# A change to a kernel

A Trainium2 kernel in raw Bass. Each change is traced through the code before it is run; then its result is given, and at the end why.

## The inputs

From the reference program:

~~~python
kernel_name = 'mk_recurrent_d1_jaxref_r4_507147'
_drawn_inputs = setup_inputs
def setup_inputs(seed: int=0):
    np.random.seed(seed)
    _w = jnp.asarray
    def _L0_attn_setup():
        import jax, jax.numpy as jnp
        import numpy as np
        import math
        NUM_RFS = 256
        DIM = 256
        OUT_DIM = 256
        B, S = (4, 512)
        def _rfs(xw, ab, AB, gs):
            dot_products = jnp.einsum('...d,rd->...r', xw, ab[:, None] * gs)
            correction = (0.5 * jnp.sum(xw * xw, axis=-1))[..., None] * (ab * ab)
            return 1.0 / math.sqrt(NUM_RFS) * AB * jnp.exp(dot_products - correction)
        key = jax.random.key(seed)
        k1, k2, k3, k4 = jax.random.split(key, 4)
        x = jax.random.normal(k1, (B, S, DIM), dtype=jnp.float32) * 0.03
        input_weights = jax.random.normal(k2, (OUT_DIM, DIM), dtype=jnp.float32) * 0.03
        xis = jax.random.uniform(k3, (NUM_RFS,), dtype=jnp.float32) * 0.5
        proj_matrix = jax.random.normal(k4, (NUM_RFS, DIM), dtype=jnp.float32)
        return {'x': x, 'input_weights': input_weights, 'xis': xis, 'proj_matrix': proj_matrix}
    _L0_attn_in = _L0_attn_setup()
    def _L0_ffn_setup():
        import jax, jax.numpy as jnp
        import numpy as np
        D_IN, D_HID = (256, 1024)
        def _ternary(key, shape):
            return jax.random.randint(key, shape, -1, 2).astype(jnp.float32)
        def _tlin(x, w, s):
            return jnp.einsum('bsi,oi->bso', x, w) * s
        key = jax.random.key(seed)
        ks = jax.random.split(key, 12)
        inv = lambda fan: 1.0 / np.sqrt(fan).astype(np.float32)
        return {'x': jax.random.normal(ks[0], (4, 512, D_IN), dtype=jnp.float32), 'w1_w': _ternary(ks[1], (D_HID, D_IN)), 'w1_s': jax.random.uniform(ks[2], (D_HID,), dtype=jnp.float32) * inv(D_IN), 'w2_w': _ternary(ks[3], (D_HID, D_IN)), 'w2_s': jax.random.uniform(ks[4], (D_HID,), dtype=jnp.float32) * inv(D_IN), 'h1_w': _ternary(ks[5], (D_HID, D_HID)), 'h1_s': jax.random.uniform(ks[6], (D_HID,), dtype=jnp.float32) * inv(D_HID), 'h2_w': _ternary(ks[7], (D_HID, D_HID)), 'h2_s': jax.random.uniform(ks[8], (D_HID,), dtype=jnp.float32) * inv(D_HID), 'w3_w': _ternary(ks[9], (D_IN, D_HID)), 'w3_s': jax.random.uniform(ks[10], (D_IN,), dtype=jnp.float32) * inv(D_HID)}
    _L0_ffn_in = _L0_ffn_setup()
    _d = {'L0_attn_x': _L0_attn_in['x'], 'L0_attn_input_weights': _L0_attn_in['input_weights'], 'L0_attn_xis': _L0_attn_in['xis'], 'L0_attn_proj_matrix': _L0_attn_in['proj_matrix'], 'L0_ffn_w1_w': _L0_ffn_in['w1_w'], 'L0_ffn_w1_s': _L0_ffn_in['w1_s'], 'L0_ffn_w2_w': _L0_ffn_in['w2_w'], 'L0_ffn_w2_s': _L0_ffn_in['w2_s'], 'L0_ffn_h1_w': _L0_ffn_in['h1_w'], 'L0_ffn_h1_s': _L0_ffn_in['h1_s'], 'L0_ffn_h2_w': _L0_ffn_in['h2_w'], 'L0_ffn_h2_s': _L0_ffn_in['h2_s'], 'L0_ffn_w3_w': _L0_ffn_in['w3_w'], 'L0_ffn_w3_s': _L0_ffn_in['w3_s']}
    _x0 = _d['L0_attn_x']
    _d['L0_attn_x'] = jax.random.normal(jax.random.fold_in(jax.random.key(seed), 1), (8, 1024, 256), dtype=_x0.dtype)
    del _x0
    return _d
def setup_inputs(seed=0):
    import zlib
    import numpy as np
    out = dict(_drawn_inputs(seed))
    spreads = {}
    factors = {}
    for name, (base, spread) in spreads.items():
        noise = np.random.default_rng([zlib.crc32(name.encode()), seed]).standard_normal(out[name].shape)
        drawn = base * np.exp(spread * noise) if base else spread * noise
        out[name] = jnp.asarray(drawn.astype(out[name].dtype))
    for name, factor in factors.items():
        out[name] = (out[name] * factor).astype(out[name].dtype)
    return out
~~~

## The kernel

This version passes the check below. Parts that the changes do not touch are left out, as marked.

~~~python
from contextlib import ExitStack
import concourse.bass as bass
from concourse import mybir
P = 128
D = 256
H = 1024
R = 256
T = 512
NB = T // P
KD = D // P
KH = H // P
Q = KH // 2
# ... lines 13 to 18 left out
BF16 = mybir.dt.bfloat16
I32 = mybir.dt.int32
PIECES = ["A11", "A21", "A12", "A22", "S2", "S3", "S4", "S1"]
# ... lines 22 to 28 stand in the diff
LOOKS = WEIGHTS // P // LOOK
LOOKS_A_TILE = 7
WARM = 14
POWER_X = 2.0 ** 18
POWER = [2.0 ** 17, 2.0 ** 12, 2.0 ** 9]
GATE_MAX, SQUARE_MAX, LEAST = 1.0 / 16.0, 1.0 / 32.0, 2.0 ** -9
# ... lines 35 to 43 stand in the diff
           (5, 3): (11,), (6, 2): (12,), (6, 3): (13,)}
ROWS0_AT = {(0, 3, 2): (0,), (0, 3, 3): (1,), (0, 4, 2): (2, 3), (0, 4, 3): (4, 5), (0, 5, 2): (6, 7), (0, 5, 3): (8, 9),
# ... lines 46 to 57 stand in the diff
    def wait_ge(self, sem, value):
        if self.seen.get(id(sem), 0) < value:
            self.seen[id(sem)] = value
            self.engine.wait_ge(sem, value)
def homes(tiles):
    at = dict(b11=2, b21=3, b12=4, b22=5, v=1, t1=0, t2=6)
    out = []
    for _ in range(tiles):
        l0 = dict(at, t3=at["b12"], t4=at["t2"])
        own = {"b11": at["v"], "b12": at["b11"], "b22": at["t1"], "b21": at["b21"]}
        at = dict(own, v=at["t2"], t1=at["b12"], t2=at["b22"])
        l1 = dict(at, t3=at["b12"], t4=at["t2"])
        last = {"b11": at["v"], "b12": at["b11"], "b22": at["t1"], "b21": at["b21"]}
        out.append((l0, l1, last))
        at = dict(b11=at["b12"], b21=at["b22"], b12=at["t2"], b22=last["b11"], v=last["b22"], t1=last["b12"], t2=last["b21"])
    return out
def build(nc, x, win, proj, cols_in, w3s_in, wT, out):
    NH = x.shape[0] // T
    NT = NH // 2
    END = NT - 1
    with ExitStack() as ctx:
# ... lines 79 to 101 left out
        with ExitStack() as first:
# ... lines 103 to 114 left out
            ring = [sf(f"ring{i}", [P, T], F32R) for i in range(RING)]
            quad = [sf(f"quad{i}", [P, Q, T]) for i in range(7)]
# ... lines 117 to 123 left out
            wsum = sf("wsum", [P, 3, SEVEN * P], F32R)
# ... lines 125 to 147 left out
        blocks = [wT[n].rearrange("(j k p) (i c) -> j i k p c", j=2, p=P, i=2) for n in ("h1", "h2")]
        four = [wT[n].rearrange("(j k p) (i c) -> k p j i c", j=2, p=P, i=2) for n in ("h1", "h2")]
        at = homes(NT)
        side = quad[6][:, :, :].rearrange("p a b -> p (a b)")
# ... lines 152 to 156 left out
        wt = quad[5][:, 0, :].rearrange("p (a b) -> p a b", a=KD)
        wide = s2[:, :, :, :].rearrange("p a b d -> p (a b d)").rearrange("p (n c) -> p n c", n=Q)
        fold = [wide, quad[1][:, :, :], quad[0][:, :, :]] + [early[:, 4 * i:4 * i + 4, :] for i in range(2)]
        def scale_col(layer, m):
            return cols_s[:, 8 * layer + m:8 * layer + m + 1]
# ... lines 162 to 169 left out
        def y_of(h):
            v = quad[at[h // 2][2]["b12"]][:, 2 * (h % 2):2 * (h % 2) + 2, :]
            return v.rearrange("p a b -> p (a b)").rearrange("p (b d) -> p b d", b=NB)
        def y_rows(h, i):
            return quad[at[h // 2][2]["b12"]][:, 2 * (h % 2) + i, :]
        def seven_places(t, p):
# ... lines 176 to 181 stand in the diff
        d_x0 = [sem(f"d_x0{i}") for i in range(2)]
        d_x = [sem(f"d_x{j}") for j in range(2)]
        d_cols, d_pj, d_wi, d_w3s, d_w3, d_res, d_out = (sem(n) for n in ("d_cols", "d_pj", "d_wi", "d_w3s", "d_w3", "d_res", "d_out"))
        d_w12 = [[sem(f"d_w12{n}{i}") for i in range(len(W12))] for n in range(2)]
        d_ring = [sem(f"d_ring{i}") for i in range(RING)]
# ... lines 187 to 199 left out
        own_amp, own_exp, own_made, silu, feat, mixed = (sem(n) for n in ("own_amp", "own_exp", "own_made", "silu", "feat", "mixed"))
        hi, last_hi, p1_kept, u2_kept, u3_kept = (sem(n) for n in ("hi", "last_hi", "p1_kept", "u2_kept", "u3_kept"))
        gelu = {n: sem("gelu_" + n) for n in ("b11", "b22", "b12", "b21")}
        seven_kept, silu_y, look_step = sem("seven_kept"), sem("silu_y"), sem("look_step")
        g1_kept, g2_kept, g3_kept, g_silu0, g_silu1, t_hi = (sem(n) for n in ("g1_kept", "g2_kept", "g3_kept", "g_silu0", "g_silu1", "t_hi"))
        stat, xn, norm, rows_lo, turned_f, g3_moved = (sem(n) for n in ("stat", "xn", "norm", "rows_lo", "turned_f", "g3_moved"))
        own_vec = sem("own_vec")
        gated, dot_sum, lo, last_lo, block_sum = (sem(n) for n in ("gated", "dot_sum", "lo", "last_lo", "block_sum"))
        c_sum = {n: sem("c_" + n) for n in ("b11", "b22", "b12")}
        proj_sum, row_sum, seven_sum, scaled_y, end_y, end_out = (sem(n) for n in ("proj_sum", "row_sum", "seven_sum", "scaled_y", "end_y", "end_out"))
        odd_count, flag_set = sem("odd_count"), sem("flag_set")
        g_c11, g_c22, g_c12, t_lo = sem("g_c11"), sem("g_c22"), sem("g_c12"), sem("t_lo")
        wsum_made = sem("wsum_made")
        const, folded, pool_y, pool_out, pool_end = (sem(n) for n in ("const", "folded", "pool_y", "pool_out", "pool_end"))
# ... lines 214 to 231 left out
            return (2 * t + L) * 8 + 2 * i + g + 1
        def n_gate(h, m):
            t, j = h // 2, h % 2
# ... lines 235 to 246 stand in the diff
            return (4 * t + n) * NB + b + 1
        def n_rows_hi(h):
            return 2 * h + 1 if h < 2 else h + 2
# ... lines 250 to 255 left out
        def n_y(h):
            return h ^ 1 if h < NH - 2 else NH - 2
# ... lines 258 to 263 left out
        ring_count = [0] * RING
        fed = []
        for n in range(len(pieces)):
            if comes_raw(n):
                fed.append((d_first[n], 16) if n < RAW else (d_first[n // 2 % 12], 48))
            else:
                ring_count[n % RING] += 16
                fed.append((d_ring[n % RING], ring_count[n % RING]))
# ... lines 272 to 281 left out
        ORDER = [("b11", 0, 0), ("b22", 1, 1), ("b12", 1, 0), ("b21", 0, 1)]
        ORDER_END = [("b22", 1, 1), ("b12", 1, 0), ("b11", 0, 0), ("b21", 0, 1)]
        LAST = {"b11": 0, "b22": 1, "b12": 2, "b21": 3}
        def order_of(t):
            return ORDER if t < END else ORDER_END
        def last_slot(t, name):
            use = {"b11": 2, "b22": t % 2, "b12": (t + 1) % 2}
            return use[name] if name != "b21" else use[order_of(t)[0][0]]
        def place_of(t, name):
            return [v for v, _, _ in order_of(t)].index(name)
        def step_of(t, n):
            return (2 * t + n // KH, n % KH) if t == 0 else (2 * t + n // EIGHT, SEVEN + n % EIGHT)
        def before(t, n):
            pairs = PAIRS if t else PAIRS0
# ... lines 296 to 299 left out
        def general_sync(e, on):
# ... lines 301 to 308 left out
            for dst, name in ((gw1, "w1"), (gw2, "w2"), (gh[0], "h1"), (gh[1], "h2"), (gw3, "w3")):
# ... lines 310 to 325 left out
        def _(e):
# ... lines 327 to 346 left out
            def feed(n):
# ... lines 348 to 355 left out
                if n >= RING:
                    on.wait_ge(*used(n - RING))
                e.dma_start(ring[n % RING][:, :].bitcast(F32), hs[L][k][:, PIECES.index(name), :]).then_inc(d_ring[n % RING], 16)
# ... lines 359 to 361 left out
            def load_res(h):
                if n_y(h):
                    on.wait_ge(d_out, 16 * n_y(h))
                e.dma_start(res[:, :, :], x_h[h]).then_inc(d_res, 16)
            def store_y(h):
                if h < NH - 2:
                    on.wait_ge(pool_out, NB * (n_y(h) + 1))
# ... lines 369 to 371 left out
            def store_s(h):
                on.wait_ge(mixed, 2 * h + 2)
# ... lines 374 to 381 left out
            for t in range(NT):
                h0, h1 = 2 * t, 2 * t + 1
# ... lines 384 to 389 left out
                else:
# ... lines 391 to 393 left out
                    else:
                        on.wait_ge(seven_mm, 7 * t)
                        e.dma_start(xin[0][:, :, :], x_h[h0]).then_inc(d_x[0], 16)
# ... lines 397 to 450 left out
        def _(e):
# ... lines 452 to 474 left out
            def feed_raw(n):
# ... lines 476 to 479 left out
                if n >= RING:
                    on.wait_ge(*used(n - RING))
                e.dma_start(ring[n % RING][:, :], blocks[L][p // 2, p % 2, k]).then_inc(fed[n][0], 16)
# ... lines 483 to 490 left out
            def rows_in(h):
                j = h % 2
                on.wait_ge(d_zout[j], 64 * (h // 2))
                on.wait_ge(gate_mm, 2 * n_step(h // 2 - 1, 2 * KH - 1 if h < 4 else 2 * EIGHT - 1))
# ... lines 495 to 498 left out
            def gate_y(h):
                on.wait_ge(silu_y, n_y(h) + 1)
                on.wait_ge(mixed, 2 * h + 2)
                for b in range(NB):
                    e.tensor_tensor(y_of(h)[:, b, :], y_of(h)[:, b, :], s[h % 2][:, b, :], ALU.mult).then_inc(pool_y, 1)
            def add_y(h):
                on.wait_ge(pool_y, NB * (n_y(h) + 1))
                on.wait_ge(d_res, 16 * (n_y(h) + 1))
                for b in range(NB):
                    e.tensor_tensor(res[:, b, :], res[:, b, :], y_of(h)[:, b, :], ALU.add).then_inc(pool_out, 1)
# ... lines 509 to 512 left out
            def sums_of_gate(part):
                a11, a12, a21, a22 = (w[:, i, 0:SEVEN * P] for w in (w2, w1) for i in range(KD))
                if part == 0:
# ... lines 516 to 518 left out
                    on.wait_ge(gate_mm, 2 * n_step(0, 2 * KH - 1))
# ... lines 520 to 566 left out
            for t in range(NT):
                h0, h1 = 2 * t, 2 * t + 1
# ... lines 569 to 645 left out
        def _(e):
# ... lines 647 to 666 left out
            def gate_banks_free(t, n, i):
                was = before(t, n)
                if was is not None:
                    on.wait_ge((silu, gated)[i], (n_step(t, was), n_gate(*step_of(t, was)))[i])
                elif t:
                    on.wait_ge((g_c12, g_silu0)[n], n_seven(t, i))
            def gate_step(t, n, g):
                h, m = step_of(t, n)
                pair = (PAIRS if t else PAIRS0)[n]
# ... lines 676 to 690 left out
            def first_free(t, bank):
# ... lines 692 to 695 left out
                else:
                    on.wait_ge(scaled_y, 2 * n_y(2 * t - 1 - (bank < 2)) + 1 + bank % 2)
            def gate_seven(t, turn, lows):
                on.wait_ge(wsum_made, 4)
                for h in (2 * t, 2 * t + 1):
                    on.wait_ge(rows_hi, n_rows_hi(h))
                    on.wait_ge(rows_lo, n_rows_lo(h))
                T_hi, T_lo = slots_hi[(t - 1) % 2], slots_lo[(t - 1) % 2]
                for p, n, g, begun in [(p, n, (lows, 1 - lows)[g], g) for g in range(2) for p, n in turn]:
                    cols_p = slice(p * P, (p + 1) * P)
                    done = n_seven(t, p)
                    bank = OTHER_BANK[p] if n in (1, 3, 6) else FIRST_BANK[p]
                    if begun:
# ... lines 709 to 716 stand in the diff
                    elif n == 3:
                        on.wait_ge(g_c11, done)
                    elif n == 4:
                        on.wait_ge(g2_kept, done)
                    elif n == 5:
                        on.wait_ge((g3_kept, g3_moved)[p % 2], n_third(t, p))
                    else:
                        on.wait_ge(g_c22, done)
                    weights = (w2[:, 0, cols_p], w2[:, 1, cols_p], w1[:, 0, cols_p], wsum[:, 0, cols_p], wsum[:, 1, cols_p],
                               w1[:, 1, cols_p], wsum[:, 2, cols_p])[n]
                    x_, T_ = (xT_lo, T_lo) if g else (xT_hi, T_hi)
                    moving = (x_[0][:, 0, :], x_[0][:, 1, :], T_[:, 1, :], T_[:, 0, :], T_[:, 2, :], T_[:, 3, :], x_[1][:, 1, :])[n]
                    mm = e.matmul(ps[:, bank, :], short(weights) if g else weights, moving, start=n in (0, 1, 3) and not begun,
                                  stop=n in (1, 5, 6) and begun == 1, skip_group_check=True)
                    if begun:
                        mm.then_inc(strassen_mm, 1)
            def dots(h, banks):
                j = h % 2
                for r in range(KD):
                    on.wait_ge(turned_f, 2 * h + 2)
                    on.wait_ge((silu, gated)[r], 2 * KH - 2 + (0 if h == 0 else 2))
# ... lines 738 to 740 left out
            def mix(t, h, banks):
                j = h % 2
                on.wait_ge(feat, n_feat(h))
                on.wait_ge(own_made, KD)
                for b in range(NB):
# ... lines 746 to 755 stand in the diff
                    if b % 2:
                        mm.then_inc(mix_mm, 1)
            def bank_free(t, L, w, m):
                if w == 0 and L == 0:
# ... lines 760 to 770 stand in the diff
                    on.wait_ge(p1_kept, n_block(t, L, m))
                elif w == 3:
                    on.wait_ge(c_sum["b11"], n_block(t, L, m))
                elif w == 4:
                    on.wait_ge(u2_kept, n_block(t, L, m))
                elif w == 5:
                    on.wait_ge(c_sum["b22"], n_block(t, L, m))
                else:
                    on.wait_ge(u3_kept, n_block(t, L, m))
            def product(t, L, w):
                slot = (t + L + w) % 2
                first, last = FAST[w][1] in ("b11", "b21", "t1"), w in (1, 5, 6)
                on.wait_ge(hi, n_split(t, L, w, 1))
                for m, g in [(m, g) for two, parts in ((0, (0, 1)), (2, (1, 0))) for g in parts for m in (two, two + 1)]:
# ... lines 785 to 789 left out
                    for k in range(Q):
                        n = n_used(t, L, w, 0) // (Q - 1) * Q + k
                        on.wait_ge(*fed[n])
                        weights = ring[n % RING][:, m * P:(m + 1) * P]
# ... lines 794 to 800 left out
            def seven(t, i):
                A, B, E = (ps[:, bank, :] for bank in (4, 5, 6))
                h0 = 2 * t + 2
                if i == 0:
                    on.wait_ge(turned_f, 2 * h0 + 2)
# ... lines 806 to 830 left out
            def down(t):
                begun = set()
                dot = 0
                for n, (name, j, kq) in enumerate(order_of(t)):
# ... lines 835 to 838 left out
                    for b, g in [(b, g) for two in (0, 2) for g in range(2) for b in (two, two + 1)]:
# ... lines 840 to 843 left out
                        elif not last and col == 0:
                            if bank < Q:
                                on.wait_ge(gelu["b21"], n_block(t, 1, bank))
# ... lines 847 to 869 left out
            for t in range(NT):
                h0, h1 = 2 * t, 2 * t + 1
# ... lines 872 to 892 left out
                    gate_step(t, m, m % 2)
                for i, turn in enumerate(ROUNDS if t else ()):
                    gate_seven(t, turn, i % 2)
# ... lines 896 to 908 stand in the diff
                down(t)
            on.wait_ge(flag_set, 1)
# ... lines 911 to 930 left out
        def _(e):
# ... lines 932 to 935 left out
            def gate_silu(t, n):
                h, m = step_of(t, n)
                on.wait_ge(gate_mm, 2 * n_step(t, n) - 1)
                if n >= 2:
                    on.wait_ge(gated, n_gate(*step_of(t, n - 2)))
                e.activation(stage[n % 2][:, :], ps[:, (PAIRS if t else PAIRS0)[n][0], :], ACT.Silu, scale=scale_col(0, m)).then_inc(silu, 1)
            def gate_seven(t, turn):
                for p, n in turn:
                    A = ps[:, FIRST_BANK[p], :]
                    c11, c12, _, c22 = seven_places(t, p)
                    if n in (0, 2) or n == 4 and p % 2 == 0:
                        on.wait_ge(strassen_mm, n_turn(t, p, n))
                    if n == 0:
                        on.wait_ge(t_lo, 2 * t)
                        e.activation(c11, A, ACT.Identity).then_inc(g1_kept, 1)
                    elif n == 2:
                        if p >= Q:
# ... lines 953 to 959 stand in the diff
                for p in ps_:
# ... lines 961 to 967 stand in the diff
                        on.wait_ge(g_c22, n_seven(t, p))
                        e.activation(c22, c22, ACT.Silu, scale=scale_col(0, p)).then_inc(g_silu1, 1)
            def rows_sums_high(t):
                here = slots_hi[t % 2]
                on.wait_ge(row_sum, 4 * t + 4)
                on.wait_ge(down_mm, n_down(t, place_of(t, "b22"), NB - 1))
                e.activation(here[:, 0:2, :], rows[:, 2:4, :], ACT.Identity, scale=POWER_X).then_inc(t_hi, 1)
                e.activation(here[:, 2:4, :], late_sums(t), ACT.Identity, scale=POWER_X).then_inc(t_hi, 1)
            def high(t, L, w, g):
                name = FAST[w][1]
# ... lines 978 to 984 stand in the diff
                    was = NW * L + w - 2
                    on.wait_ge(prod, n_prod(t, was // NW, was % NW, Q - 1))
# ... lines 987 to 991 left out
                e.activation(both(slots_hi[i], g), both(quad[at[t][L][name]], g), ACT.Identity, scale=POWER[L]).then_inc(hi, 1)
            def high_last(t, name, g):
# ... lines 994 to 1000 left out
                elif name == "b21":
                    on.wait_ge(down_mm, n_down(t, 0, NB - 1))
                else:
                    on.wait_ge(prod, n_prod(t, 1, {"b22": 5, "b12": 6}[name], Q - 1))
                e.activation(both(slots_hi[i], g), both(quad[at[t][2][name]], g), ACT.Identity, scale=POWER[2]).then_inc(last_hi, 1)
            def mixed_out(t, h, banks):
                j = h % 2
                for i in range(2):
                    on.wait_ge(mix_mm, 2 * h + i + 1)
                    if h < 2:
                        on.wait_ge(d_fold[0], 16)
                    else:
                        on.wait_ge(pool_y, NB * (n_y(h - 2) + 1))
                        on.wait_ge(d_s[j], 16 * (h // 2))
                    e.activation(pair_rows(s[j], i), ps[:, banks[i], :], ACT.Identity).then_inc(mixed, 1)
            def features(t, j):
                on.wait_ge(seven_sum, 7 * (t - 1) + (5, 7)[j])
                here = quad[at[t][0]["v"]][:, KD * j:KD * j + KD, :]
                e.activation(here, here, ACT.Exp).then_inc(feat, 1)
            def silu_out(h):
                on.wait_ge(scaled_y, 2 * n_y(h) + 2)
                e.activation(y_of(h), y_of(h), ACT.Silu).then_inc(silu_y, 1)
            def block_out(t, L, name, m, kept):
                i = 2 + L
                col = scale_col(i, Q * (int(name[1]) - 1) + m)
                q = quad[kept]
                on.wait_ge(c_sum[name], n_block(t, L, m))
                e.activation(q[:, m, :], q[:, m, :], ACT.Gelu, scale=col).then_inc(gelu[name], 1)
            def product_out(t, L, w, m):
                v, b11, b21, t1 = (at[t][L][n] for n in ("v", "b11", "b21", "t1"))
# ... lines 1031 to 1033 left out
                if w == 0:
                    e.activation(quad[v][:, m, :], here, ACT.Identity).then_inc(p1_kept, 1)
                elif w == 2:
                    e.activation(quad[b11][:, m, :], here, ACT.Identity).then_inc(u2_kept, 1)
                elif w == 4:
                    e.activation(quad[t1][:, m, :], here, ACT.Identity).then_inc(u3_kept, 1)
                elif w == 6:
                    e.activation(quad[b21][:, m, :], here, ACT.Gelu, scale=scale_col(2 + L, Q + m)).then_inc(gelu["b21"], 1)
# ... lines 1042 to 1044 left out
                elif before_w == 4:
                    block_out(t, L, "b22", before_m, t1)
# ... lines 1047 to 1061 left out
            def seven_out(t, i):
                A = ps[:, 4, :]
                place = at[t + 1][0]["v"]
                on.wait_ge(seven_mm, 7 * t + i + 1)
                if i == 0:
                    on.wait_ge(last_lo, n_last(t, LAST["b22"], 1))
                    e.activation(quad[place][:, 0, :], A, ACT.Identity).then_inc(seven_kept, 1)
                elif i == 2:
                    e.activation(quad[place][:, KD, :], A, ACT.Identity).then_inc(seven_kept, 1)
                elif i == 4:
                    e.activation(quad[place][:, KD + 1, :], A, ACT.Identity).then_inc(seven_kept, 1)
# ... lines 1073 to 1082 left out
            for t in range(NT):
                h0, h1 = 2 * t, 2 * t + 1
                for m in range(KH if t == 0 else 0):
# ... lines 1086 to 1102 left out
                    gate_silu(t, m)
                if t:
                    for i, turn in enumerate(ROUNDS):
                        gate_seven(t, turn)
                        if i == 0:
                            features(t, 1)
                    for part in range(2):
                        gate_silus(t, part, (0, 1))
# ... lines 1111 to 1127 stand in the diff
                    gate_silu(t, KH + n)
                if t == 0:
                    e.activation(amp[:, 0, :], xis, ACT.Exp).then_inc(own_amp, 1)
# ... lines 1131 to 1134 left out
                        on.wait_ge(own_vec, AMPS + 2)
                        e.activation(WS[:, r, :], WF[:, r, :], ACT.Copy, scale=amp[:, 2, r:r + 1]).then_inc(own_made, 1)
                    on.wait_ge(d_fold[1], 16)
# ... lines 1138 to 1147 stand in the diff
                    for w in range(NW):
                        for m in range(Q):
                            if m < 2:
# ... lines 1151 to 1154 left out
                                elif w == NW - 1:
                                    high_last(t, "b22", m)
                            if 0 < t < END and (L, w, m) in ((1, 2, 3), (1, 6, 2)):
                                rows_high(h0 + 2 + (w == 6))
                            if t == 0 and (L, w, m) in ((1, 4, 3), (1, 6, 2)):
                                rows_high(h0 + w // 2)
# ... lines 1161 to 1163 left out
                            if t and m % 2:
                                step = 4 * LOOKS_A_TILE * (t - 1) + 2 * (L * NW + w) + m // 2
                                if step < 4 * LOOKS:
                                    look(step)
# ... lines 1168 to 1170 left out
                for n in range(4):
                    if t < END and n == 2:
                        rows_sums_high(t)
                    if n == (3 if t < END else 2):
                        silu_out(h1)
# ... lines 1176 to 1180 left out
                    if n == 0:
                        for g in range(2):
                            high_last(t, "b21", g)
# ... lines 1184 to 1192 left out
        def general_vector(e, on):
            var, y, u = (sm[:, i, 0:NB] for i in range(3))
            count = [0]
            def step(made):
                made.then_inc(g_stat, 1)
                count[0] += 1
            for h in range(NH):
                on.wait_ge(g_x, 16 * (h + 1))
                for b in range(NB):
                    step(e.bn_stats(st[:, b, :], gxin[:, b, :]))
                    on.wait_ge(g_stat, count[0])
                    step(e.bn_aggr(mv[:, b, :], st[:, b, :]))
                on.wait_ge(g_stat, count[0])
                step(e.tensor_scalar(var, mv[:, 0:NB, 1], 1e-5, None, ALU.add))
                on.wait_ge(g_stat, count[0])
                step(e.tensor_scalar(y.bitcast(I32), var.bitcast(I32), 1, None, ALU.logical_shift_right))
                on.wait_ge(g_stat, count[0])
                step(e.tensor_scalar(y.bitcast(I32), y.bitcast(I32), -1.0, RSQRT_SEED, ALU.mult, ALU.add))
                for _ in range(3):
                    on.wait_ge(g_stat, count[0])
                    step(e.scalar_tensor_tensor(out=u, in0=y, scalar=-0.5, in1=y, op0=ALU.mult, op1=ALU.mult))
# ... lines 1214 to 1236 left out
        def _(e):
            on = Once(e)
            stats = [0]
            def step(made):
# ... lines 1241 to 1277 left out
            def aggregate(n0, n1):
                on.wait_ge(stat, stats[0])
                for i in range(n0, n1):
                    step(e.bn_aggr(mv[:, i, :], st[:, i, :]))
            def seed(n0, n1):
                var, y = (sm[:, i, n0:n1] for i in (0, 1))
                on.wait_ge(stat, stats[0])
                step(e.tensor_scalar(var, mv[:, n0:n1, 1], 1e-5, None, ALU.add))
                on.wait_ge(stat, stats[0])
                step(e.tensor_scalar(y.bitcast(I32), var.bitcast(I32), 1, None, ALU.logical_shift_right))
                on.wait_ge(stat, stats[0])
                step(e.tensor_scalar(y.bitcast(I32), y.bitcast(I32), -1.0, RSQRT_SEED, ALU.mult, ALU.add))
            def newton(n0, n1):
                var, y, u = (sm[:, i, n0:n1] for i in range(3))
                on.wait_ge(stat, stats[0])
                step(e.scalar_tensor_tensor(out=u, in0=y, scalar=-0.5, in1=y, op0=ALU.mult, op1=ALU.mult))
                on.wait_ge(stat, stats[0])
                step(e.tensor_tensor(u, u, var, ALU.mult))
                on.wait_ge(stat, stats[0])
                step(e.scalar_tensor_tensor(out=y, in0=u, scalar=1.5, in1=y, op0=ALU.add, op1=ALU.mult))
            def norms(h, n0, n1):
# ... lines 1299 to 1303 left out
                step(e.tensor_tensor(q, mv[:, n0:n1, 1], y, ALU.mult))
                on.wait_ge(stat, stats[0])
                e.scalar_tensor_tensor(out=q, in0=q, scalar=-0.5 * D, in1=y, op0=ALU.mult, op1=ALU.mult).then_inc(norm, 1)
            def next_rows(h0, i):
                if i < 4:
                    means(h0 + i // 2, 2 * (i % 2))
# ... lines 1310 to 1315 left out
                elif i < 13:
                    for b in range(2):
                        normalise(h0 + (i - 9) // 2, 2 * ((i - 9) % 2) + b, stats[0])
                else:
                    norms(h0 + 1, 0, 2 * NB)
# ... lines 1321 to 1344 left out
                                       op0=ALU.mult, op1=ALU.subtract).then_inc(rows_lo, 1)
            def gate(t, n):
                h, m = step_of(t, n)
# ... lines 1348 to 1353 stand in the diff
                                       scalar=scale_col(1, m), in1=stage[n % 2][:, :], op0=ALU.mult, op1=ALU.mult).then_inc(gated, 1)
            def gate_seven(t, turn):
                for p, n in turn:
                    if n == 4 and p % 2:
                        on.wait_ge(strassen_mm, n_turn(t, p, n))
                        e.tensor_copy(seven_places(t, p)[3], ps[:, FIRST_BANK[p], :]).then_inc(g3_moved, 1)
                for p, n in turn:
                    B, done = ps[:, OTHER_BANK[p], :], n_seven(t, p)
                    c11, c12, _, c22 = seven_places(t, p)
                    if n == 1:
                        on.wait_ge(strassen_mm, n_turn(t, p, n))
                        on.wait_ge(g1_kept, done)
                        e.tensor_tensor(c11, B, c11, ALU.add).then_inc(g_c11, 1)
                    elif n == 4:
                        on.wait_ge((g3_kept, g3_moved)[p % 2], n_third(t, p))
                        e.tensor_tensor(c22, B, c22, ALU.add).then_inc(g_c22, 1)
                    elif n == 6:
# ... lines 1371 to 1384 stand in the diff
                    on.wait_ge(t_hi, 2 * t + g + 1)
                    e.scalar_tensor_tensor(out=here[:, 2 * g:2 * g + 2, :], in0=v, scalar=POWER_X, in1=high[:, 2 * g:2 * g + 2, :].bitcast(F32),
                                           op0=ALU.mult, op1=ALU.subtract).then_inc(t_lo, 1)
            def low(t, L, w, g):
                i = (t + L + w) % 2
                on.wait_ge(hi, n_split(t, L, w, g))
                e.scalar_tensor_tensor(out=both(slots_lo[i], g), in0=both(quad[at[t][L][FAST[w][1]]], g), scalar=POWER[L],
                                       in1=both(slots_hi[i], g).bitcast(F32), op0=ALU.mult, op1=ALU.subtract).then_inc(lo, 1)
            def low_last(t, name, g):
                i = last_slot(t, name)
                on.wait_ge(last_hi, n_last(t, LAST[name], g))
                e.scalar_tensor_tensor(out=both(slots_lo[i], g), in0=both(quad[at[t][2][name]], g), scalar=POWER[2],
                                       in1=both(slots_hi[i], g).bitcast(F32), op0=ALU.mult, op1=ALU.subtract).then_inc(last_lo, 1)
            def subtract(t, L, i, g):
                for name in SUMS[i][1:]:
# ... lines 1400 to 1412 stand in the diff
                e.tensor_tensor(dst, a, b, ALU.subtract).then_inc(block_sum, 1)
            def product_out(t, L, w, m):
                v, b11, t1 = (at[t][L][n] for n in ("v", "b11", "t1"))
                here = ps[:, 4 * (w % 2) + m, :]
                if w == 1:
                    on.wait_ge(prod, n_prod(t, L, w, m))
                    on.wait_ge(p1_kept, n_block(t, L, m))
                    e.tensor_tensor(quad[v][:, m, :], here, quad[v][:, m, :], ALU.add).then_inc(c_sum["b11"], 1)
                elif w == 4:
                    on.wait_ge(u3_kept, n_block(t, L, m))
                    e.tensor_tensor(quad[t1][:, m, :], ps[:, Q + m, :], quad[t1][:, m, :], ALU.add).then_inc(c_sum["b22"], 1)
                elif w == 5:
                    on.wait_ge(prod, n_prod(t, L, w, m))
                    on.wait_ge(u2_kept, n_block(t, L, m))
                    e.tensor_tensor(quad[b11][:, m, :], here, quad[b11][:, m, :], ALU.add).then_inc(c_sum["b12"], 1)
# ... lines 1428 to 1446 left out
            def sums_of_rows(t):
                h0, h1 = 2 * t + 2, 2 * t + 3
                b11, b21, b12, b22 = xTf[0][:, 0, :], xTf[0][:, 1, :], xTf[1][:, 0, :], xTf[1][:, 1, :]
                t1, t2, t34 = stage[0][:, :], stage[1][:, :], late_sums(t)
                on.wait_ge(turned_f, 2 * h1 + 2)
                if t == 0:
                    on.wait_ge(feat, 2 * KD)
                e.tensor_tensor(t1, b12, b11, ALU.subtract).then_inc(row_sum, 1)
                on.wait_ge(row_sum, 4 * t + 1)
                e.tensor_tensor(t2, b22, t1, ALU.subtract).then_inc(row_sum, 1)
                on.wait_ge(lo, n_split(t, 1, 4, 1))
                e.tensor_tensor(t34[:, 0, :], b22, b12, ALU.subtract).then_inc(row_sum, 1)
                on.wait_ge(row_sum, 4 * t + 2)
                e.tensor_tensor(t34[:, 1, :], b21, t2, ALU.subtract).then_inc(row_sum, 1)
            def seven(t, i):
                B, A, E = (ps[:, bank, :] for bank in (5, 4, 6))
                f = quad[at[t + 1][0]["v"]]
# ... lines 1464 to 1516 left out
            for t in range(NT):
                h0, h1 = 2 * t, 2 * t + 1
                for m in range(KH if t == 0 else 0):
# ... lines 1520 to 1549 left out
                    gate(t, m)
                if t:
                    scale_y(h0 - 2)
                    for turn in ROUNDS:
# ... lines 1554 to 1574 stand in the diff
                    gate(t, KH + n)
                if t == 0:
                    on.wait_ge(own_amp, 1)
# ... lines 1578 to 1594 left out
                for L in range(2):
                    for w in range(NW):
                        for m in range(Q):
                            if m < 2:
                                if w < NW - 1 and (L, w) != (0, 0):
                                    low(t, L, w + 1, m)
                                elif w == NW - 1 and L == 0:
                                    low(t, 1, 0, m)
                                elif w == NW - 1:
                                    low_last(t, "b22", m)
# ... lines 1605 to 1626 left out
                            if 0 < t < END and L == 0:
                                for i in ROWS_AT.get((w, m), ()):
                                    next_rows(h0 + 2, i)
                            if 0 < t < END and L == 1:
                                if (w, m) in ((2, 2), (5, 3)):
                                    turn_blocks(h0 + 2 + (w == 5))
                                elif (w, m) in ((3, 3), (6, 2)):
                                    split_rows(h0 + 2 + (w == 6))
# ... lines 1635 to 1661 left out
                for n in range(4):
# ... lines 1663 to 1676 left out
                    if t == END and n == 1:
                        on.wait_ge(silu_y, n_y(h1) + 1)
                        on.wait_ge(mixed, 2 * h1 + 2)
                        gated_all = step(e.tensor_tensor(y_of(h1), y_of(h1), s[1][:, :, :], ALU.mult))
                        on.wait_ge(stat, gated_all)
                        on.wait_ge(d_res, 16 * (n_y(h1) + 1))
                        e.tensor_tensor(res[:, :, :], res[:, :, :], y_of(h1), ALU.add).then_inc(end_out, 1)
# ... lines 1684 to 1687 left out
            def end_gated(b):
                on.wait_ge(silu_y, NH - 1 + b + 1)
                on.wait_ge(mixed, 2 * (NH - 2) + 2)
# ... lines 1691 to 1736 left out
~~~

## The check

Each version is built for the chip and then run in the instruction-level simulator with its race detector on. The run must end, and the outputs must be finite and agree with the reference within bounds. A version can fail by a data race, a semaphore race, a deadlock, NaN or inf, wrong values, a read of memory that it has not written, or a refusal by the build. The simulator fills memory that was never written with NaN and refuses most reads of bytes that still belong to an earlier tile.

## Change 1, to the kernel above

~~~diff
--- before.py
+++ after.py
@@ -22,7 +22,7 @@
 FAST = [("A11", "b11"), ("A12", "b21"), ("S2", "t2"), ("S1", "t1"), ("S3", "t3"), ("S4", "b22"), ("A22", "t4")]
 SUMS = [("t1", "b12", "b11"), ("t2", "b22", "t1"), ("t3", "b22", "b12"), ("t4", "b21", "t2")]
 NW = len(FAST)
-RING = 12
+RING = 11
 RAW = 8
 WEIGHTS = 2 * D * H + 2 * H * H + H * D
 LOOK = 512
@@ -35,9 +35,9 @@
 W12 = [(0, 2), (2, 4), (4, 8)]
 FOLD = [0, 1, 2, 4, 3, 4, 3, 4]
 GATE = ["b11", "b21", "t2", "t1", "t3", "t4", "b22"]
-SEVEN = 6
+SEVEN = 7
 EIGHT = KH - SEVEN
-FIRST_BANK, OTHER_BANK = (7, 5, 2, 3, 0, 1), (4, 6, 0, 1, 2, 3)
+FIRST_BANK, OTHER_BANK = (7, 5, 2, 3, 7, 0, 1), (4, 6, 0, 1, 5, 2, 3)
 ROUNDS = [[(p, n) for p, n in ((0, i), (1, i), (2, i - 1), (3, i - 1)) if 0 <= n < len(GATE)] for i in range(len(GATE) + 1)]
 ROUNDS[5] = ROUNDS[5][2:] + ROUNDS[5][:2]
 ROWS_AT = {(0, 3): (0,), (1, 3): (1,), (2, 2): (2,), (2, 3): (3, 4), (3, 2): (5, 6), (3, 3): (7, 8), (4, 2): (9,), (4, 3): (10,),
@@ -46,12 +46,13 @@
             (1, 0, 2): (10,), (1, 0, 3): (11,), (1, 1, 2): (12,), (1, 1, 3): (13,)}
 MORE = [[(p, n) for p in range(Q, SEVEN)] for n in range(len(GATE))]
 TURN = {pn: i for i, pn in enumerate(sum(ROUNDS + MORE, []))}
-TURNS = [("step", 0), ("round", 0), ("round", 1), ("step", 1), ("round", 2), ("round", 3), ("step", 2), ("round", 4), ("step", 3),
-         ("round", 5), ("round", 6)]
-GATED = {(m, j): i for i, (m, j) in enumerate([(0, 0), (0, 1), (1, 0), (1, 1), (6, 0), (2, 0), (2, 1), (7, 0), (3, 0), (3, 1),
-                                               (6, 1), (7, 1), (4, 0), (4, 1), (5, 0), (5, 1)])}
+TURNS = [("step", 0), ("round", 0), ("round", 1), ("round", 2), ("step", 1), ("round", 3), ("round", 4), ("mix", 0), ("round", 5),
+         ("round", 6), ("mix", 1)]
+GATED = {(m, j): i for i, (m, j) in enumerate([(0, 0), (0, 1), (1, 0), (1, 1), (7, 0), (2, 0), (2, 1), (3, 0), (3, 1), (7, 1),
+                                               (4, 0), (5, 0), (6, 0), (4, 1), (5, 1), (6, 1)])}
 PAIRS0 = [((6, 7), (4, 5), (2, 3))[n % 3] for n in range(2 * KH)]
-PAIRS = [(4, 6), (7, 5), (4, 6), (7, 5)]
+PAIRS = [(4, 6), (4, 6)]
+MIX0, MIX = ((4, 5), (6, 7)), ((4, 6), (7, 5))
 class Once:
     def __init__(self, engine):
         self.engine, self.seen = engine, {}
@@ -176,6 +177,9 @@
             b11, b12, b21, b22, t2 = (quad[at[t][0][n]] for n in ("b11", "b12", "b21", "b22", "t2"))
             if p < Q:
                 return b11[:, p, :], b12[:, p, :], b22[:, p, :], t2[:, p, :]
+            if p == SEVEN - 1:
+                t1 = quad[at[t][0]["t1"]]
+                return b21[:, p - Q, :], b22[:, p - Q, :], t1[:, 3, :], t1[:, 2, :]
             return b21[:, p - Q, :], b22[:, p - Q, :], t2[:, p - 2, :], t2[:, p - Q, :]
         def late_sums(t):
             return quad[at[t][1]["b12"]][:, 0:2, :]
@@ -235,12 +239,14 @@
             if t == 0:
                 return KH * j + m + 1
             return 2 * KH * t + GATED[m, j] + 1
+        def n_gate_both(h, m):
+            return max(n_gate(h, m), n_gate(h, m + 1))
         def n_step(t, n):
             return n + 1 if t == 0 else 2 * KH + 2 * EIGHT * (t - 1) + n + 1
         def n_seven(t, p):
             return SEVEN * (t - 1) + p + 1
         def n_third(t, p):
-            return SEVEN // 2 * (t - 1) + p // 2 + 1
+            return (SEVEN + 1 - p % 2) // 2 * (t - 1) + p // 2 + 1
         def n_turn(t, p, n):
             return len(TURN) * (t - 1) + TURN[p, n] + 1
         def n_down(t, n, b):
@@ -709,8 +715,10 @@
                         pass
                     elif n < 2 and p < Q:
                         first_free(t, bank)
+                    elif n < 2 and p == Q:
+                        on.wait_ge(g_silu0, n_seven(t, n))
                     elif n < 2:
-                        on.wait_ge((g_c12, g_silu0)[n], n_seven(t, p - 2))
+                        on.wait_ge((g_c12, g_silu0)[n], n_seven(t, p - 3))
                     elif n == 2:
                         on.wait_ge(t_lo, 2 * t)
                         on.wait_ge(g1_kept, done)
@@ -746,10 +754,10 @@
                     if b % 2 == 0:
                         if t == 0:
                             on.wait_ge(dot_sum, 2 * h + b // 2 + 1)
-                        elif b // 2 == j:
-                            on.wait_ge(silu, n_step(t, 2 + j))
+                        elif j == 0:
+                            on.wait_ge(*((silu, n_step(t, 1)), (gated, n_gate(*step_of(t, 1))))[b // 2])
                         else:
-                            on.wait_ge(gated, n_gate(*step_of(t, 3 - j)))
+                            on.wait_ge((g_silu0, g_c12)[b // 2], n_seven(t, Q))
                     for r in range(KD):
                         mm = e.matmul(ps[:, banks[b // 2], (b % 2) * D:(b % 2 + 1) * D],
                                       quad[at[t][0]["v"]][:, KD * j + r, b * P:(b + 1) * P], WS[:, r, :], start=r == 0, stop=r == KD - 1)
@@ -760,11 +768,11 @@
                     if t == 0:
                         on.wait_ge(*((turned_f, 4) if m < 2 else ((silu, gated)[m - 2], 2 * KH - 1)))
                     else:
-                        on.wait_ge((g_silu0, g_c12)[m // 2], n_seven(t, Q + m % 2))
+                        on.wait_ge((g_silu0, g_c12)[m // 2], n_seven(t, Q + 1 + m % 2))
                 elif w == 0:
                     on.wait_ge(gelu["b21"], n_block(t, 0, m))
                 elif w == 1 and L == 0:
-                    on.wait_ge(mixed, 4 * t + m + 1)
+                    on.wait_ge(mixed, 4 * t + ((0, 3, 1, 2)[m] if t else m) + 1)
                 elif w == 1:
                     on.wait_ge(c_sum["b12"], n_block(t, 0, m))
                 elif w == 2:
@@ -896,13 +904,15 @@
                 for i, (kind, n) in enumerate(TURNS if t else [("step", KH + n) for n in range(KH)]):
                     if kind == "step":
                         gate_step(t, n, i % 2)
+                    elif kind == "round":
+                        gate_seven(t, MORE[n], i % 2)
                     else:
-                        gate_seven(t, MORE[n], i % 2)
+                        mix(t, 2 * t + n, MIX[n])
                 if t == 0:
                     dots(h0, (4, 5))
                     dots(h1, (6, 7))
-                mix(t, h0, (4, 5))
-                mix(t, h1, (6, 7))
+                    mix(t, h0, MIX0[0])
+                    mix(t, h1, MIX0[1])
                 for L in range(2):
                     for w in range(NW):
                         product(t, L, w)
@@ -953,7 +963,9 @@
                             on.wait_ge(gated, n_gate(2 * t, p - Q))
                         e.activation(c12, A, ACT.Identity).then_inc(g2_kept, 1)
                     elif n == 4 and p % 2 == 0:
-                        if p >= Q:
+                        if p == SEVEN - 1:
+                            on.wait_ge(pool_out, NB * (n_y(2 * t - 1) + 1))
+                        elif p >= Q:
                             on.wait_ge(gated, n_gate(2 * t + 1, p - Q))
                         e.activation(c22, A, ACT.Identity).then_inc(g3_kept, 1)
             def gate_silus(t, part, ps_):
@@ -961,7 +973,9 @@
                     _, _, c21, c22 = seven_places(t, p)
                     if part == 0:
                         on.wait_ge(strassen_mm, n_turn(t, p, 5))
-                        if p >= Q:
+                        if p == SEVEN - 1:
+                            on.wait_ge(pool_out, NB * (n_y(2 * t - 1) + 1))
+                        elif p >= Q:
                             on.wait_ge(gated, n_gate(2 * t + 1, p - 2))
                         e.activation(c21, ps[:, FIRST_BANK[p], :], ACT.Silu, scale=scale_col(0, p)).then_inc(g_silu0, 1)
                     else:
@@ -978,7 +992,7 @@
                 if name[0] == "t":
                     on.wait_ge(block_sum, n_sum(t, L, int(name[1]) - 1, g))
                 elif L == 0:
-                    on.wait_ge(gated, n_gate(2 * t + int(name[2]) - 1, Q * (int(name[1]) - 1) + 2 * g + 1))
+                    on.wait_ge(gated, n_gate_both(2 * t + int(name[2]) - 1, Q * (int(name[1]) - 1) + 2 * g))
                 else:
                     on.wait_ge(gelu[name], n_block(t, 0, 2 * g + 1))
                 if L or w >= 2:
@@ -1111,17 +1125,16 @@
                     gate_silus(t, 0, (2, 3))
                     gate_silu(t, 0)
                     gate_seven(t, MORE[0])
+                    gate_silus(t, 1, (2, 3))
+                    gate_seven(t, MORE[2])
+                    gate_silu(t, 1)
                     silu_out(h0 - 2)
-                    gate_silus(t, 1, (2, 3))
-                    gate_silu(t, 1)
-                    gate_seven(t, MORE[2])
-                    gate_silu(t, 2)
                     gate_seven(t, MORE[4])
                     high(t, 0, 0, 0)
-                    gate_silu(t, 3)
-                    gate_silus(t, 0, (4, 5))
-                    gate_silus(t, 1, (4, 5))
                     high(t, 0, 0, 1)
+                    gate_silus(t, 1, (4,))
+                    gate_silus(t, 0, (4, 5, 6))
+                    gate_silus(t, 1, (5, 6))
                 for n in range(0 if t else KH):
                     if n < Q:
                         high(t, 0, n // 2, n % 2)
@@ -1138,10 +1151,10 @@
                     for n in range(2 * KD):
                         on.wait_ge(dot_sum, n + 1)
                         e.activation(quad[at[0][0]["v"]][:, n, :], stage[n % 2][:, :], ACT.Exp).then_inc(feat, 1)
-                mixed_out(t, h0, (4, 5))
+                mixed_out(t, h0, (MIX if t else MIX0)[0])
                 if t:
                     high(t, 0, 1, 0)
-                mixed_out(t, h1, (6, 7))
+                mixed_out(t, h1, (MIX if t else MIX0)[1])
                 if t:
                     high(t, 0, 1, 1)
                 for L in range(2):
@@ -1348,6 +1361,8 @@
                 name = "b" + str(m // Q + 1) + str(h % 2 + 1)
                 on.wait_ge(gate_mm, 2 * n_step(t, n))
                 on.wait_ge(silu, n_step(t, n))
+                if t and name == "b22":
+                    on.wait_ge(gated, n_gate(2 * t, m - Q))
                 if t == 0 and name == "b22":
                     on.wait_ge(own_dots, KD)
                 e.scalar_tensor_tensor(out=quad[at[t][0][name]][:, m % Q, :], in0=ps[:, (PAIRS if t else PAIRS0)[n][1], :],
@@ -1371,14 +1386,16 @@
                         on.wait_ge(strassen_mm, n_turn(t, p, n))
                         on.wait_ge(g2_kept, done)
                         e.tensor_tensor(c12, B, c12, ALU.add).then_inc(g_c12, 1)
-            def gate_block(t, p):
+            def gate_block(t, p, halves=(0, 1)):
                 c11, c12, c21, c22 = seven_places(t, p)
-                on.wait_ge(g_silu0, n_seven(t, p))
-                on.wait_ge(g_c11, n_seven(t, p))
-                e.scalar_tensor_tensor(out=c11, in0=c11, scalar=scale_col(1, p), in1=c21, op0=ALU.mult, op1=ALU.mult).then_inc(gated, 1)
-                on.wait_ge(g_silu1, n_seven(t, p))
-                on.wait_ge(g_c12, n_seven(t, p))
-                e.scalar_tensor_tensor(out=c12, in0=c12, scalar=scale_col(1, p), in1=c22, op0=ALU.mult, op1=ALU.mult).then_inc(gated, 1)
+                if 0 in halves:
+                    on.wait_ge(g_silu0, n_seven(t, p))
+                    on.wait_ge(g_c11, n_seven(t, p))
+                    e.scalar_tensor_tensor(out=c11, in0=c11, scalar=scale_col(1, p), in1=c21, op0=ALU.mult, op1=ALU.mult).then_inc(gated, 1)
+                if 1 in halves:
+                    on.wait_ge(g_silu1, n_seven(t, p))
+                    on.wait_ge(g_c12, n_seven(t, p))
+                    e.scalar_tensor_tensor(out=c12, in0=c12, scalar=scale_col(1, p), in1=c22, op0=ALU.mult, op1=ALU.mult).then_inc(gated, 1)
             def rows_sums_low(t):
                 high, here = slots_hi[t % 2], slots_lo[t % 2]
                 for g, v in enumerate((rows[:, 2:4, :], late_sums(t))):
@@ -1400,13 +1417,14 @@
                     if name[0] == "t":
                         on.wait_ge(block_sum, n_sum(t, L, int(name[1]) - 1, g))
                     elif L == 0:
-                        on.wait_ge(gated, n_gate(2 * t + int(name[2]) - 1, Q * (int(name[1]) - 1) + 2 * g + 1))
+                        on.wait_ge(gated, n_gate_both(2 * t + int(name[2]) - 1, Q * (int(name[1]) - 1) + 2 * g))
                     else:
                         on.wait_ge(gelu[name], n_block(t, 0, 2 * g + 1))
                 if t == 0 and L == 0 and i == 0:
                     on.wait_ge(d_fold[2], 16)
                 elif L == 0 and i == 0:
                     on.wait_ge(pool_out, NB * (n_y(2 * t - 2) + 1))
+                    on.wait_ge(gated, n_gate(2 * t + 1, SEVEN - 1))
                 if t == 0 and L == 0 and i == 1:
                     on.wait_ge(own_made, KD)
                 dst, a, b = (both(quad[at[t][L][n]], g) for n in SUMS[i])
@@ -1554,21 +1572,21 @@
                         gate_seven(t, turn)
                     gate_block(t, 0)
                     gate_block(t, 1)
+                    gate(t, 0)
                     gate_seven(t, MORE[1])
-                    gate(t, 0)
                     gate_block(t, 2)
+                    gate_block(t, 3)
                     gate(t, 1)
-                    gate_block(t, 3)
                     gate_seven(t, MORE[4])
-                    gate(t, 2)
                     low(t, 0, 0, 0)
-                    gate(t, 3)
+                    low(t, 0, 0, 1)
                     gate_seven(t, MORE[6])
-                    gate_block(t, 4)
-                    gate_block(t, 5)
-                    low(t, 0, 0, 1)
+                    for p in range(Q, SEVEN):
+                        gate_block(t, p, (0,))
                     low(t, 0, 1, 0)
                     low(t, 0, 1, 1)
+                    for p in range(Q, SEVEN):
+                        gate_block(t, p, (1,))
                 for n in range(0 if t else KH):
                     if n < Q:
                         low(t, 0, n // 2, n % 2)
~~~

### Trace

1. The diff in order.
- `RING` 12 to 11: ring tiles, `d_ring`.
- `SEVEN` 6 to 7, so `EIGHT` = 1; `FIRST_BANK`, `OTHER_BANK`: new row for p=4, old rows 4 and 5 become 5 and 6.
- `TURNS`, `GATED`, `PAIRS`, `MIX0`, `MIX`: tile order, `gated` counts, banks.
- `seven_places`: p=6 uses `t1` slots 3 and 2.
- `n_gate_both` new; `n_third` recounted.
- PE: bank waits in `gate_seven`, `mix`, `bank_free`; mixes join `TURNS`.
- ACT: waits on `pool_out` for p=6, `high` on `n_gate_both`, new tile order, mix banks.
- DVE: a `gated` wait in `gate`, `gate_block` in halves, waits in `subtract`, new order.

2. Space. `wsum` is `[P, 3, SEVEN * P]` in F32R: growth 3·128·4 = 1536 bytes per partition. One ring tile of 512·4 = 2048 bytes goes. The printed total shrinks.

3. Ring. Both feeds wait `used(n - RING)` and index `n % RING`, and `fed` counts per slot with the same modulus. Piece 11 now takes slot 0 after `used(0)`. A raw pair sharing `d_first[n // 2 % 12]` at 48, such as 24 and 25, needs `used(13)` and `used(14)`, both earlier. The order of calls on the feeding queues is left out. No printed line breaks.

4. Do the counters match issue order? DVE for t>0 gates blocks 0, 1, then `gate(t, 0)` (7,0), blocks 2, 3, `gate(t, 1)` (7,1), then (4,0),(5,0),(6,0) and (4,1),(5,1),(6,1). That is `GATED` entry for entry, 16 in all. `n_third`: even p 0,2,4,6 give 8//2 = 4 per tile, odd p 1,3,5 give 7//2 = 3. `TURN` has 49 entries and `TURNS` issues rounds 0 to 6 in order. `g_silu0`, `g_silu1`, `g_c12` go up in p order; `gate_silus(t, 1, (4,))` before part 0 uses separate semaphores. The counts hold.

5. PSUM banks in MORE. p=4 n=0 takes bank 7, last read by the p=0 silu: `g_silu0, n_seven(t, 0)`. n=1 takes bank 5, last read by the p=1 silu: `n_seven(t, 1)`. p=5 takes 0 and 2: `g_c12` and `g_silu0` of p-3 = 2, whose banks are OTHER 0 and FIRST 2. p=6 takes 1 and 3 from p=3 likewise. Steps use (4, 6): the first waits `g_c12` for p=0 and 1, owners of 4 and 6; the second depends on the left-out body of `before`, which should name step 0, giving `silu` and `gated`.

6. Mix banks. Mix 0 on (4, 6) waits `silu` of step 1 for bank 4 and `gated` of step 1 for bank 6. Mix 1 on (7, 5) waits `g_silu0` and `g_c12` of p=4. Product w=0 banks 0..3 wait on p=5, 6, 5, 6 through `Q + 1 + m % 2`. Product w=1 banks 4,5,6,7 wait for mixed offsets 0,3,1,2; evacuation order is 4,6,7,5. All agree, and t=0 keeps m order with `MIX0`.

7. Does p=6 overwrite live data? `homes` makes `t1` of tile t the previous `last["b12"]`, which is `y_of(2t-2)` in slots 0:2 and `y_of(2t-1)` in 2:4. Slots 3 and 2 therefore hold y of 2t-1, last read by Pool in `add_y`. ACT waits `pool_out, NB * (n_y(2t-1) + 1)` = 4(2t-1) with `n_y(2t-1)` = 2t-2, before both writes. At t=1 that is 4, the first half finished. The later `subtract` into `t1` waits `gated, n_gate(2t+1, 6)`, the sixteenth count, after the final read. Both ends are ordered.

8. Other slots. c11 of p=6 is `b21[:, 2]`; the step takes `b21[:, 3]`. The n=0 write waits `t_lo, 2 * t`, after the previous tile's DVE lows. c12 is `b22[:, 2]`, formerly c21 of p=2, guarded by `gated, n_gate(2t, 2)`. The second step writes `b22[:, 3]`, c21 of p=3; the new DVE wait `gated, n_gate(2t, 3)` covers it.

9. Could moving mix 0 before rounds 5 and 6 let `high(t, 0, 1, 0)` overwrite `T_hi`? Its slot is (t+1)%2, the same as (t-1)%2, and round 5 still reads `T_[:, 3, :]`. `mix_mm` for h0 now proves only rounds through 4. But ACT has already run `gate_silus(t, 0, (4, 5, 6))`, whose last wait is `strassen_mm, n_turn(t, 6, 5)`, the final matmul of round 5. The Trainium skill's TensorE page says matmuls complete in program order, so every T read is over; round 6 reads only `xT`. `low(t, 0, 1, ...)` follows `hi` and is covered too.

10. Block names. `high` of b11 g=1 needs (2,0),(3,0): index 7. b21 g=0 needs (4,0),(5,0); g=1 needs the greater of (6,0) and (7,0), index 12, which `n_gate_both` selects. (7,0) comes earlier, so the maximum is right.

11. Deadlock. PE step 0 and rounds 0, 1 need the silus of p 0 to 3, which ACT issues before MORE[0]. Round 2 needs `g1_kept` from MORE[0], which needs step 0 and round 0. Step 1 needs DVE `gate(t, 0)`. Round 3 needs DVE MORE[1]; round 4 needs `g2_kept` from ACT MORE[2], whose p=6 wait (2,0) is met by block 2. Mix 0 needs DVE `gate(t, 1)`, fed by ACT `gate_silu(t, 1)`. Round 5 needs ACT and DVE MORE[4]. DVE lows of w=1 need highs after both mixes, which need the first halves already gated; second halves come after and nothing before them waits on those. No cycle appears.

12. The new early `pool_out` wait: `add_y(2t-1)` needs `silu_out(2t-1)`, issued in tile t-1, and `d_res` for 2t-1, which waits only on earlier stores. The queue positions of `load_res` and `add_y` are left out, so no printed cycle goes through tile t.

13. `rows_in` waits for the last gate step, which now follows round 2 rather than rounds 0 to 4. Its destination is left out. Rounds 3 and 4 read `wsum` and T, rounds that already ran after the old last step read `xT[1]` and T, and nothing printed shows an overlap.

14. Forecast: the riskiest new access is ACT writing c21 and c22 of p=6 over the old y rows, closed by the `pool_out` wait. The T-slot overwrite is closed by the round 5 count. What remains is the unseen queue order; a clean run is expected, with deadlock or a race as the residual risk.

Verdict before the run: it passes the check (chance of passing: 80 in 100).

### Result

The version passed the check. It also gave the right result on a Trainium2 chip.

## Why change 1 passed

A near version failed with a data race:

~~~text
RaceCondition: Single-core race (core 0)
WRITE(quad1) without proper synchronization with prior op READ(quad1) which is DVE instruction #276, but this WRITE is only synchronized with DVE instructions through #271.
[cut]
~~~

From that version to this one:

~~~diff
--- before.py
+++ after.py
@@ -1425,4 +1425,5 @@
                 elif L == 0 and i == 0:
                     on.wait_ge(pool_out, NB * (n_y(2 * t - 2) + 1))
+                    on.wait_ge(gated, n_gate(2 * t + 1, SEVEN - 1))
                 if t == 0 and L == 0 and i == 1:
                     on.wait_ge(own_made, KD)
~~~

At t=1, `homes` puts `t1` in quad1. The added row of `seven_places` lends slots 3 and 2 of `t1` to p=6 as c21 and c22. `gate_block(t, 6, (1,))` reads c22 there. Later `subtract` overwrites the quad with `t1 = b12 - b11`, on DVE as well.

Its operand waits do not reach that read. The highest, for b12 with g=1, is index 8 of `GATED`, the 9th of the tile's 16 counts. The added `on.wait_ge(gated, n_gate(2 * t + 1, SEVEN - 1))` is index 15, the 16th count, 32 at t=1: exactly that read.

The near version differs by this line alone. Its message names a write to quad1 against a DVE read #276, ordered only through #271. #276 is likely the c22 read. Counting back over the two other second halves and `low(t, 0, 1, 0)` and `low(t, 0, 1, 1)`, #271 is the first half of p=6. That fits: `low(t, 0, 1, 1)` waits for the high of b21 half 1, which waits for (6, 0), the 13th count.

The deciding rule, from the message, which names a DVE read, and from the repaired line, which stands in the DVE's `subtract`: a write behind an earlier read of the same bytes on the Vector engine still needs a wait that covers the read, or an explicit drain. The skill warns of same-engine read-after-write on DVE; it states nothing as direct for this write after read.

The trace in hindsight. Step 7 decided it: it follows `t1` from the old y rows to the `subtract` and closes the end with the sixteenth `gated` count, the line the near version lacks. Step 14 names the other end of the same slots as riskiest.

Step 11 is false in "PE step 0 and rounds 0, 1 need the silus of p 0 to 3": `(g_c12, g_silu0)[n]` makes step 0 wait for `g_c12`, as step 5 says, and p=5 and p=6 in round 0 wait for `g_c12` too. Also false is "highs after both mixes": `high(t, 0, 1, 0)` stands before `mixed_out(t, h1, ...)`.

Steps 3, 5, 11, 12 and 13 lean on left-out lines: feed order, `before`, queue positions and the target of `rows_in`. The pass settles these for this version in the simulator; the separate chip run gave the right result.

To carry over. When a change lends part of a buffer to a new use, check that the buffer's next writer stands behind a wait that covers the last new read, or an explicit drain, even when reader and writer share the Vector engine.
